# A change to a kernel

A Trainium2 kernel in raw Bass. Each change is traced through the code before it is run; then its result is given, and at the end why.

## The inputs

From the reference program:

~~~python
kernel_name = 'mk_perceiver_d2_seqx_r8_5c90c6'
~~~

The reference program's inputs, by name, type and shape:

~~~text
x: float32 [64, 32, 128]
ctx_1024: float32 [64, 257, 128]
mask_Bx1x1xS2_ff0: float32 [64, 1, 1, 257]
L0_xattn_Wq: float32 [128, 128]
L0_xattn_bq: float32 [128]
L0_xattn_Wk: float32 [128, 128]
L0_xattn_bk: float32 [128]
L0_xattn_Wv: float32 [128, 128]
L0_xattn_bv: float32 [128]
L0_xattn_Wo: float32 [128, 128]
L0_xattn_bo: float32 [128]
L0_attn_phazor: float32 [128, 2]
L0_attn_phazor_init: float32 [128, 2]
L0_attn_last_conv_re: float32 [128]
L0_attn_last_conv_im: float32 [128]
L0_ffn_Wg: float32 [128, 16]
L0_ffn_bg: float32 [16]
L0_ffn_W1: float32 [16, 128, 512]
L0_ffn_b1: float32 [16, 512]
L0_ffn_W2: float32 [16, 512, 128]
L0_ffn_b2: float32 [16, 128]
L1_xattn_Wq: float32 [3, 128, 128]
L1_xattn_bq: float32 [128]
L1_xattn_Wk: float32 [3, 128, 128]
L1_xattn_bk: float32 [128]
L1_xattn_Wv: float32 [3, 128, 128]
L1_xattn_bv: float32 [128]
L1_xattn_Wo: float32 [128, 128]
L1_xattn_bo: float32 [128]
L1_attn_wq: float32 [128, 128]
L1_attn_bq: float32 [128]
L1_attn_wk: float32 [128, 128]
L1_attn_bk: float32 [128]
L1_attn_wv: float32 [128, 128]
L1_attn_bv: float32 [128]
L1_attn_wo: float32 [128, 128]
L1_attn_bo: float32 [128]
L1_ffn_q_w: float32 [1024, 128]
L1_ffn_k_w: float32 [1024, 128]
L1_ffn_v_w: float32 [64, 128, 128]
L1_ffn_o_w: float32 [64, 128, 128]
L1_ffn_sel_v_w: float32 [64, 128]
L1_ffn_sel_o_w: float32 [64, 128]
L1_ffn_route_scale: float32 [1]
~~~

## The kernel

This version passes the check below. Parts that the changes do not touch are left out, as marked.

~~~python
from contextlib import ExitStack
import math
import numpy as np
import concourse.bass as bass
from concourse import mybir
ALU = mybir.AluOpType
ACT = mybir.ActivationFunctionType
F32 = mybir.dt.float32
BF16 = mybir.dt.bfloat16
F32R = mybir.dt.float32r
U32 = mybir.dt.uint32
AX_X = mybir.AxisListType.X
B = 64
L = 32
D = 128
S = 257
NH = 16
DH = D // NH
PT = 128
TPB = PT // L
NT = B // TPB
TOK = B * L
HG = 4
SF = 2
# ... lines 25 to 36 left out
FP = 128
# ... lines 38 to 76 left out
def wait_count(eng, sem, count):
    if isinstance(count, int) and count <= 0:
        return
    eng.wait_ge(sem, count)
def live(i, j, lag, total=B, per=TPB):
    return not isinstance(i, int) or 0 <= per * i + j - lag < total
def live_tile(i, lag):
    return not isinstance(i, int) or 0 <= i - lag < NT
# ... lines 85 to 106 left out
def token_stats(nc, st, dve, x_done, count, x_seen, t):
    dve.wait_ge(x_done, count)
# ... lines 109 to 111 left out
def layer_norm(nc, st, tag, padded=False, products=(), first=False, loads=None, on_group=None, on_scalar=None,
               stats_made=False):
    st.xnT = st.xnT_pad[:, :, 1:L + 1] if padded else st.xnT_flat.rearrange("p (b l) -> p b l", l=L)
    with ExitStack() as ctx:
# ... lines 116 to 125 left out
        with nc.Block() as block:
# ... lines 127 to 166 left out
            def _(act):
# ... lines 168 to 172 left out
                for k in range(NT // G):
                    act.wait_ge(turned, k + 1)
                    nc.scalar.activation(xnT[:, 4 * G * k:4 * G * (k + 1), :],
                                         st.psum[:, k % 2, :].rearrange("p (b l) -> p b l", l=L),
                                         ACT.Copy).then_inc(xnT_done, 1)
# ... lines 178 to 211 left out
def cross_attention_over_queries(nc, st):
    psum, cst, x = st.psum, st.cst, st.x
    qT = st.qT
    with ExitStack() as ctx:
# ... lines 216 to 227 left out
        prob = sb("prob", [PT, 4, SF * NH, L])
# ... lines 229 to 242 left out
        heads = sb("heads", [PT, TPB * L])
# ... lines 244 to 249 left out
        wq, wk, wv, wo = (st.w[n] for n in ("L0_xattn_Wq", "L0_xattn_Wk", "L0_xattn_Wv", "L0_xattn_Wo"))
# ... lines 251 to 264 left out
        with nc.Block() as block:
            @block.sync
            def _(sp):
                sp.dma_start(left_in[:], st.ctx[:, S - 1, :]).then_inc(lload, 16)
# ... lines 269 to 281 left out
            def _(pe):
                pe.wait_ge(lload, 16)
                nc.tensor.transpose(psum[:, 4, 0:B], left_in[:], cst["ident"][0:B, 0:B]).then_inc(lturn, 1)
                pe.wait_ge(lkept, 1)
                nc.tensor.matmul(psum[:, 5, 0:B], wk, leftT[:], start=True, stop=True)
                nc.tensor.matmul(psum[:, 5, B:2 * B], wv, leftT[:], start=True, stop=True).then_inc(lkv, 1)
# ... lines 288 to 298 left out
            def _(dve):
                dve.wait_ge(lturn, 1)
                nc.vector.tensor_copy(leftT[:], psum[:, 4, 0:B]).then_inc(lkept, 1)
                dve.wait_ge(lkv, 1)
                nc.vector.tensor_scalar(klT[:], psum[:, 5, 0:B], bk, None, ALU.add).then_inc(lkv_kept, 1)
                nc.vector.tensor_scalar(vlT[:], psum[:, 5, B:2 * B], bvc, None, ALU.add).then_inc(lkv_kept, 1)
                dve.wait_ge(lkv_kept, 2)
                nc.vector.tensor_tensor(lprod[:], qT[:].rearrange("p (b l) -> p b l", l=L),
                                        klT[:].unsqueeze(2).broadcast_to([PT, B, L]), ALU.mult).then_inc(lprod_done, 1)
# ... lines 308 to 389 left out
        (turned, left_put, ctxT_kept, kT_kept, v_done, v_kept, qbd_done, s_done, top_done, sub_done, exp_done,
         total_done, inv_done, vz_done, pv_done, attn_kept, pairs_done, heads_done, summed_done, o_done, x_done) = map(sem, (
# ... lines 392 to 396 left out
        T_BANK, KV_BANK, O_BANK, A_BANK = 4, 5, 6, 7
        V_AT = SF * PT
        KV, SC, PV, OUT = 1, 2, 4, 2
        with nc.Block() as block:
# ... lines 401 to 411 left out
            def _(pool):
                def step(i):
                    for j in range(TPB):
                        if live(i, j, 0):
# ... lines 416 to 418 left out
                            nc.gpsimd.tensor_copy(ctxT[:, j, S:S + 1], leftT[:, bass.ds(n, 1)]).then_inc(left_put, 1)
                        if live(i, j, KV):
                            n = TPB * i + j - KV
                            wait_count(pool, s_done, n - 1)
                            nc.gpsimd.tensor_tensor(
                                qbd[:, (j - KV) % 2], qT[:, bass.ds(n * L, L)].unsqueeze(1).broadcast_to([PT, NH, L]),
                                cst["head16"].unsqueeze(2).broadcast_to([PT, NH, L]), ALU.mult).then_inc(qbd_done, 1)
# ... lines 426 to 440 left out
                        if j == 1 and live_tile(i, OUT):
                            pool.wait_ge(pairs_done, i - OUT + 1)
                            nc.gpsimd.tensor_tensor(heads[:], pairs[:, 0], pairs[:, 1], ALU.add
                                                    ).then_inc(heads_done, 1)
                            pool.wait_ge(heads_done, i - OUT + 1)
                            wait_count(pool, o_done, i - OUT)
# ... lines 447 to 450 left out
            def _(pe):
                def step(i):
                    for j in range(TPB):
# ... lines 454 to 499 left out
                        if j == 2 and live_tile(i, OUT):
                            t = i - OUT
                            pe.wait_ge(summed_done, t + 1)
                            wait_count(pe, x_done, t)
                            o = psum[:, O_BANK, 0:D]
                            nc.tensor.matmul(o, summed[:], wo, start=True, stop=False)
                            nc.tensor.matmul(o, cst["ones"][0:1, :], st.row["L0_xattn_bo"], start=False, stop=True
                                             ).then_inc(o_done, 1)
                tile_steps(pe, step)
            @block.vector
            def _(dve):
                def step(i):
                    for j in range(TPB):
                        n = TPB * i + j
                        if j == 3 and live_tile(i, OUT):
                            dve.wait_ge(o_done, i - OUT + 1)
                            xt = x[:, bass.ds(i - OUT, 1), :].rearrange("p o d -> p (o d)")
                            nc.vector.tensor_tensor(xt, xt, psum[:, O_BANK, 0:D], ALU.add).then_inc(x_done, 1)
# ... lines 518 to 522 left out
                        if live(i, j, SC + 1):
# ... lines 524 to 526 left out
                            nc.vector.tensor_reduce(total[:, c % 2], prob[:, c], AX_X, ALU.add).then_inc(total_done, 1)
# ... lines 528 to 585 left out
class ContextProjection:
# ... lines 587 to 605 left out
    def project(self, pe, g, j):
        nc, st, n = self.nc, self.st, 4 * g + j
        bank = self.BANKS + 2 * (j % 2)
# ... lines 609 to 617 left out
        for tap in range(3):
            mm = nc.tensor.matmul(st.psum[:, bank + 1, 0:S], st.convw[:, 1, tap, :], self.ctxT[:, j, tap:tap + S],
                                  start=(tap == 0), stop=(tap == 2))
        mm.then_inc(self.k_done, 1)
    def keep(self, act, g, j):
        nc, st, n = self.nc, self.st, 4 * g + j
        bank = self.BANKS + 2 * (j % 2)
        act.wait_ge(self.v_done, n + 1)
        wait_count(act, self.store_done[j], 16 * g)
        nc.scalar.activation(self.v[:, j, :], st.psum[:, bank, 0:SF * D], ACT.Copy).then_inc(self.v_kept, 1)
        act.wait_ge(self.k_done, n + 1)
        nc.scalar.activation(st.ctx_all[:, bass.ds(n, 1), 0:S].rearrange("p o s -> p (o s)"),
                             st.psum[:, bank + 1, 0:S], ACT.Identity, bias=st.col["L1_xattn_bk"]
                             ).then_inc(self.k_kept, 1)
        act.wait_ge(self.v_kept, n + 1)
        act.dma_start(st.v_dram[bass.ds(n, 1)].rearrange("o p d -> p (o d)"), self.v[:, j, :]
# ... lines 634 to 648 left out
def long_convolution(nc, st, ahead):
    x, psum = st.x, st.psum
    with ExitStack() as ctx:
# ... lines 652 to 657 left out
        y = sb("y", [PT, B, L])
        tap_done, turned, x_done = map(sem, ("tap_done", "turned", "x_done"))
        with nc.Block() as block:
# ... lines 661 to 667 left out
            def _(dve):
                nc.vector.scalar_tensor_tensor(y[:], st.xnT, filt[:, 0:1],
                                               past[:].unsqueeze(1).broadcast_to([PT, B, L]),
# ... lines 671 to 675 left out
                for k in range(4):
                    dve.wait_ge(turned, k + 1)
                    xk = x[:, 4 * k:4 * (k + 1), :].rearrange("p t d -> p (t d)")
                    nc.vector.tensor_tensor(xk, xk, psum[:, k, :], ALU.add).then_inc(x_done, 1)
                    dve.wait_ge(x_done, k + 1)
# ... lines 681 to 693 left out
def routed_ffn(nc, st, ahead, once):
    x, xn, psum, cst = st.x, st.xn, st.psum, st.cst
    with ExitStack() as ctx:
# ... lines 697 to 709 left out
        before = sb("before", [PT, 2, NT, NE])
# ... lines 711 to 732 left out
        with nc.Block() as block:
# ... lines 734 to 741 left out
            def _(pe):
                nc.tensor.transpose(psum[:, 2, 0:NE * HC], b1[:], cst["ident"][0:NE * HC, 0:NE * HC]
# ... lines 744 to 748 left out
                nc.tensor.matmul(psum[:, 1, 0:NT * NE], cst["upto"], onehot[:], start=True, stop=False)
                nc.tensor.matmul(psum[:, 1, 0:NT * NE], cst["ones"], before[:, 0], start=False, stop=True
# ... lines 751 to 754 left out
            def _(act):
# ... lines 756 to 758 left out
                nc.scalar.activation(b1T[:], psum[:, 2, 0:NE * HC], ACT.Copy)
                ahead.run(act, ahead.keep, ROUTE_AHEAD)
            @block.vector
            def _(dve):
# ... lines 763 to 775 left out
                counted(nc.vector.scalar_tensor_tensor(cand[:], logit[:], 0.0,
                                                       cst["rank16"].unsqueeze(1).broadcast_to([PT, NT, NE]),
# ... lines 778 to 809 left out
                counted(nc.vector.tensor_tensor(dstf, slot, cst["token_row"], ALU.subtract))
# ... lines 811 to 815 left out
                counted(nc.vector.tensor_tensor(dstf, dstf, cst["token_row"], ALU.add))
# ... lines 817 to 819 left out
            def _(pool):
                pool.wait_ge(dst_done, 1)
                pool.wait_ge(zero_stored, 16)
                for t in range(NT):
                    nc.gpsimd.indirect_dma_start(
                        out=slots, out_offset=bass.IndirectOffsetOnAxis(ap=dst[:, t:t + 1], axis=0),
# ... lines 826 to 832 left out
        is_live = lambda i, j, lag: live(i, j, lag, NE, EB)
# ... lines 834 to 836 left out
        with nc.Block() as block:
            @block.sync
            def _(sp):
                def step(i):
                    for j in range(EB):
                        e = EB * i + j
                        if is_live(i, j, 0):
                            wait_count(sp, turned, e - EB + 1)
                            sp.dma_start(rows[:, j, :], slots[bass.ds(e * CAP, CAP), :]).then_inc(row_in[j], 16)
# ... lines 846 to 849 left out
                            sp.dma_start(b2[:, j, :], st.dram["L0_ffn_b2"][bass.ds(e, 1), :]).then_inc(w_in[j], 16)
# ... lines 851 to 855 left out
            def _(act):
                def step(i):
                    for j in range(EB):
                        e = EB * i + j
                        if is_live(i, j, HL):
# ... lines 861 to 863 left out
                            for k in range(HC):
                                a = nc.scalar.activation(hT[:, c, k, :], psum[:, 1 + c % 2, CAP * k:CAP * (k + 1)],
                                                         ACT.Relu, bias=b1T[:, bass.ds(m * HC + k, 1)])
                            a.then_inc(hT_kept, 1)
                        for k in (2 * j - 1, 2 * j):
                            if live(i, k, 0, 2 * NE, 2 * EB):
# ... lines 870 to 872 left out
            def _(pe):
                def step(i):
                    for j in range(EB):
# ... lines 876 to 890 left out
                        if is_live(i, j, YL):
# ... lines 892 to 897 left out
                            nc.tensor.matmul(psum[:, 3, 0:D], cst["ones"][0:1, :], b2[:, c, :],
# ... lines 899 to 919 left out
            def _(pool):
                def step(i):
                    for j in range(EB):
                        if is_live(i, j, YL):
                            m, c = EB * i + j - YL, (j - YL) % EB
                            pool.wait_ge(y_kept, m + 1)
                            pool.dma_start(answers[bass.ds(m * CAP, CAP), :], y[:, c, :]).then_inc(y_stored[c], 16)
# ... lines 927 to 929 left out
        with nc.Block() as block:
# ... lines 931 to 944 left out
            def _(pool):
                for t in range(NT):
                    nc.gpsimd.indirect_dma_start(
                        out=back[:, t, :], out_offset=None, in_=answers,
                        in_offset=bass.IndirectOffsetOnAxis(ap=src[:, t:t + 1], axis=0)
# ... lines 950 to 965 left out
class ConvAttentionOnce:
    def __init__(self, nc, st, ctx):
        self.nc, self.st = nc, st
        self.mask_dram = nc.dram_tensor("mask_dram", (B, S), F32).ap()
        self.vleft_dram = nc.dram_tensor("vleft_dram", (B, HG, D), F32).ap()
        kept = lambda n, shape, dt=F32: ctx.enter_context(nc.sbuf_tensor("d_" + n, shape, dt))
        self.out_bias = kept("out_bias", [1, D])
    def take_room(self, ctx):
        nc = self.nc
        sb = lambda n, shape, dt=F32: ctx.enter_context(nc.sbuf_tensor("d_" + n, shape, dt))
        self.last_in, self.lastT = sb("last_in", [B, 2, D]), sb("lastT", [PT, 2, B])
        self.vleft = sb("vleft", [B, HG, D])
        self.mask = sb("mask", [B, S])
# ... lines 979 to 983 left out
    def load(self, sp):
        sp.dma_start(self.last_in[:], self.st.ctx[:, S - 2:S, :]).then_inc(self.pre_in, 16)
# ... lines 986 to 995 left out
    def products(self, pe):
        nc, st, psum = self.nc, self.st, self.st.psum
        pe.wait_ge(self.pre_in, 32)
        for r in range(2):
            mm = nc.tensor.transpose(psum[:, 0, B * r:B * (r + 1)], self.last_in[:, r, :], st.cst["ident"][0:B, 0:B])
# ... lines 1001 to 1003 left out
        for r in range(2):
            mm = nc.tensor.matmul(psum[0:B, 1, 0:D], self.lastT[:, r, :], st.convw[:, 2, r, :],
                                  start=(r == 0), stop=(r == 1))
        mm.then_inc(self.vleft_done, 1)
    def vector(self, dve):
        nc, st, psum, cst = self.nc, self.st, self.st.psum, self.st.cst
# ... lines 1010 to 1012 left out
        nc.vector.tensor_copy(self.lastT[:], psum[:, 0, 0:2 * B].rearrange("p (r b) -> p r b", r=2)
                              ).then_inc(self.last_kept, 1)
        dve.wait_ge(self.vleft_done, 1)
        nc.vector.tensor_tensor(self.vleft[:], psum[0:B, 1, 0:D].unsqueeze(1).broadcast_to([B, HG, D]),
                                cst["own_group"][0:B, :].rearrange("p (g d) -> p g d", g=HG), ALU.mult
                                ).then_inc(self.vleft_kept, 1)
        nc.vector.tensor_tensor(self.out_bias[:], psum[0:1, 2, 0:D], st.row["L1_xattn_bo"], ALU.add)
def conv_cross_attention(nc, st, once):
    psum, cst, x, qT = st.psum, st.cst, st.x, st.qT
    with ExitStack() as ctx:
# ... lines 1023 to 1027 left out
        out_bias, wo = once.out_bias, st.w["L1_xattn_Wo"]
        HALF = HG // 2
        vl = sb("vl", [HG, 4, D])
        mask = sb("mask_rows", [PT, 4, S])
        v = sb("v", [PT, 4, SF * D])
        qbd = sb("qbd", [PT, 2, NH, L])
        prob = sb("prob", [PT, 2, HG, S])
        ntop = sb("ntop", [PT, 2, HG])
        total = sb("total", [PT, 2, HG])
        inv = sb("inv", [PT, 2, HG])
        invrep = sb("invrep", [PT, 2, HG, 32])
        pT = sb("pT", [PT, 2, 2, HALF, SF, PT])
        plT = sb("plT", [HG, 2, PT])
        scale = sb("scale", [PT, 2, PT])
        attn = sb("attn", [PT, HG, TPB, L])
        pairs = sb("pairs", [PT, 2, TPB * L])
        heads = sb("heads", [PT, TPB * L])
        load_done = [sem(f"load_done{k}") for k in range(4)]
        (qbd_done, inv_done, invrep_done, turned_l, plT_kept, pv_done, scale_kept, attn_done, pairs_done, heads_done,
         o_done, x_done, x_seen) = map(sem, ("qbd_done", "inv_done", "invrep_done", "turned_l", "plT_kept", "pv_done", "scale_kept",
                       "attn_done", "pairs_done", "heads_done", "o_done", "x_done", "x_seen"))
# ... lines 1049 to 1055 stand in the diff
            @block.sync
            def _(sp):
                def step(i):
                    for j in range(TPB):
                        n = TPB * i + j
                        if live(i, j, 0):
# ... lines 1062 to 1064 left out
                            sp.dma_start(mask[:, j, :], once.mask_dram[bass.ds(n, 1), :].broadcast_to([PT, S])).then_inc(load_done[j], 16)
                steps(sp, step)
            @block.gpsimd
            def _(pool):
                def step(i):
                    for j in range(TPB):
                        n = TPB * i + j
                        if live(i, j, 0):
                            wait_count(pool, s_done[1], n - 1)
                            nc.gpsimd.tensor_tensor(
                                qbd[:, j % 2], qT[:, bass.ds(n * L, L)].unsqueeze(1).broadcast_to([PT, NH, L]),
                                cst["head16"].unsqueeze(2).broadcast_to([PT, NH, L]), ALU.mult).then_inc(qbd_done, 1)
                        if live(i, j, PV):
# ... lines 1078 to 1080 left out
                            nc.gpsimd.tensor_tensor(invrep[:, c], inv[:, c].unsqueeze(2).broadcast_to([PT, HG, 32]),
                                                    cst["own_head"].rearrange("p (g r) -> p g r", g=HG), ALU.mult
# ... lines 1083 to 1085 left out
            def _(pe):
                def step(i):
                    for j in range(TPB):
                        n = TPB * i + j
                        if live(i, j, 0):
                            pe.wait_ge(load_done[j], 48 * (i + 1))
                            pe.wait_ge(qbd_done, n + 1)
                            keys = st.ctx_all[:, bass.ds(n, 1), 0:S].rearrange("p o s -> p (o s)")
                            for a in range(2):
                                wait_count(pe, masked_done[a], n)
                                for g in range(HALF * a, HALF * (a + 1)):
                                    mm = nc.tensor.matmul(
                                        psum[:, g, 0:S], qbd[:, j % 2, HG * g:HG * (g + 1), :].rearrange(
                                            "p h l -> p (h l)"), keys, start=True, stop=True)
                                mm.then_inc(s_done[a], 1)
                        if live(i, j, TL):
                            m, c = n - TL, (j - TL) % 2
                            for a in range(2):
                                pe.wait_ge(exp_done[a], m + 1)
                                wait_count(pe, pT_kept[a], m)
                                for g in range(HALF):
                                    for t in range(SF):
                                        at = PT * (SF * g + t)
                                        mm = nc.tensor.transpose(psum[:, T_BANK + a, at:at + PT],
                                                                 prob[:, c, HALF * a + g, PT * t:PT * (t + 1)],
                                                                 st.ident)
                                mm.then_inc(turned[a], 1)
# ... lines 1113 to 1119 stand in the diff
                                             ).then_inc(o_done, 1)
                        if live(i, j, PV):
                            m, c = n - PV, (j - PV) % 2
                            at = psum[:, A_BANK, 256 * c:256 * c + PT]
                            for a in range(2):
                                pe.wait_ge(pT_kept[a], m + 1)
                            pe.wait_ge(plT_kept, m + 1)
                            if c == 0:
                                wait_count(pe, attn_done, (TPB * i + j - PV) // 2 if isinstance(i, int)
                                           else 2 * i + (j - PV) // 2)
                            nc.tensor.matmul(at, vl[:, (j - PV) % 4, :], plT[:, c, :], start=True, stop=False)
                            for t in range(SF):
                                for g in range(HG):
# ... lines 1133 to 1136 left out
                                        start=False, stop=(t == SF - 1), tile_position=(0, 32 * g))
                            pe.wait_ge(invrep_done, m + 1)
                            nc.tensor.matmul(psum[:, A_BANK, 256 * c + PT:256 * (c + 1)],
                                             invrep[:, c].rearrange("p g r -> p (g r)"), st.ident,
                                             start=True, stop=True).then_inc(pv_done, 1)
# ... lines 1142 to 1150 stand in the diff
            def _(dve):
                def step(i):
                    for j in range(TPB):
                        n = TPB * i + j
                        for a in range(2):
                            if live(i, j, 0):
# ... lines 1157 to 1159 left out
                                half = slice(HALF * a, HALF * (a + 1))
                                dve.wait_ge(s_done[a], n + 1)
                                nc.vector.tensor_tensor(prob[:, j % 2, half], psum[:, half, 0:S], mask[
                                    :, j, :].unsqueeze(1).broadcast_to([PT, HALF, S]), ALU.add
                                    ).then_inc(masked_done[a], 1)
                                dve.wait_ge(masked_done[a], n + 1)
                                wait_count(dve, exp_done[a], n - 1)
                                nc.vector.tensor_reduce(ntop[:, j % 2, half], prob[:, j % 2, half], AX_X, ALU.max,
                                                        negate=True).then_inc(ntop_done[a], 1)
                            if a == 0 and j % 2 == 0 and live(i, j, NORM):
                                m = n - NORM
                                pair = (j - NORM) // 2 % 2
                                count = m // 2 if isinstance(m, int) else 2 * i + (j - NORM) // 2
                                dve.wait_ge(scale_kept, count + 1)
                                if pair == 0:
                                    wait_count(dve, pairs_done, i - 1 if j == 0 else i)
                                both = psum[:, A_BANK, :].rearrange("p (c w) -> p c w", c=2)[:, :, 0:PT]
                                nc.vector.tensor_tensor(
                                    attn[:, :, 2 * pair:2 * pair + 2, :].rearrange("p h b l -> p b h l"),
                                    both.rearrange("p b (h l) -> p b h l", h=HG),
                                    scale[:].rearrange("p b (h l) -> p b h l", h=HG), ALU.mult).then_inc(attn_done, 1)
                            if a == 0 and j == 2 and live_tile(i, 1):
                                dve.wait_ge(attn_done, 2 * i)
                                nc.vector.tensor_tensor(pairs[:], attn[:, 0:2].rearrange("p h b l -> p h (b l)"),
                                                        attn[:, 2:4].rearrange("p h b l -> p h (b l)"), ALU.add
                                                        ).then_inc(pairs_done, 1)
                                dve.wait_ge(pairs_done, i)
                                wait_count(dve, o_done, i - 1)
                                nc.vector.tensor_tensor(heads[:], pairs[:, 0], pairs[:, 1], ALU.add
                                                        ).then_inc(heads_done, 1)
                        if j == 3 and live_tile(i, 1):
                            dve.wait_ge(o_done, i)
                            xt = x[:, bass.ds(i - 1, 1), :].rearrange("p o d -> p (o d)")
                            nc.vector.tensor_tensor(xt, xt, psum[:, O_BANK, 0:D], ALU.add).then_inc(x_done, 1)
                            token_stats(nc, st, dve, x_done, i, x_seen, i - 1)
                        if live(i, j, TL):
                            m, c = n - TL, (j - TL) % 2
                            for a in range(2):
                                dve.wait_ge(exp_done[a], m + 1)
                            wait_count(dve, invrep_done, m - 1)
                            nc.vector.reciprocal(inv[:, c], total[:, c]).then_inc(inv_done, 1)
                            dve.wait_ge(turned[1], m + 1)
                            wait_count(dve, pv_done, m - 1)
# ... lines 1203 to 1206 left out
            def _(act):
                nc.scalar.preload_act_table(ACT.Exp)
                def step(i):
                    for j in range(TPB):
                        n = TPB * i + j
                        if j % 2 == 0 and live(i, j, NORM):
# ... lines 1213 to 1217 left out
                            nc.scalar.activation(scale[:], both, ACT.Copy).then_inc(scale_kept, 1)
                        for a in range(2):
                            if live(i, j, 0):
# ... lines 1221 to 1223 left out
                                for g in range(HALF * a, HALF * (a + 1)):
                                    ins = nc.scalar.activation(prob[:, j % 2, g, :], prob[:, j % 2, g, :], ACT.Exp,
# ... lines 1226 to 1228 left out
                            if a == 0 and live(i, j, TL):
                                m, c = n - TL, (j - TL) % 2
                                act.wait_ge(turned[0], m + 1)
                                wait_count(act, pv_done, m - 1)
                                nc.scalar.activation(pT[:, c, 0].rearrange("p g t k -> p (g t k)"),
                                                     psum[:, T_BANK, :], ACT.Copy).then_inc(pT_kept[0], 1)
# ... lines 1235 to 1241 stand in the diff
def rope_self_attention(nc, st):
    psum, cst, x = st.psum, st.cst, st.x
    q, rk = st.qT, st.xn_flat
    with ExitStack() as ctx:
        sb = lambda n, shape, dt=F32: ctx.enter_context(nc.sbuf_tensor("e_" + n, shape, dt))
        sems = []
# ... lines 1248 to 1251 left out
        out_bias = sb("out_bias", [1, D])
        wq, wk, wv, wo = (st.w["L1_attn_" + n] for n in ("wqT", "wkT", "wvT", "woT"))
# ... lines 1254 to 1259 left out
        with nc.Block() as block:
            @block.tensor
            def _(pe):
                for k in range(8):
                    wait_count(pe, sin_done, k - 3)
                    nc.tensor.matmul(psum[:, k % 4, :], cst["rotate"], raw[:, k // 4, 512 * (k % 4):512 * (k % 4 + 1)],
                                     start=True, stop=True).then_inc(rotated, 1)
                nc.tensor.matmul(psum[0:1, 4, 0:D], st.col["L1_attn_bv"], wo, start=True, stop=True
                                 ).then_inc(bias_done, 1)
            @block.gpsimd
            def _(pool):
                for k, to in enumerate((q[:], rk)):
                    nc.gpsimd.tensor_tensor(by_batch(to), by_batch(raw[:, k]), over_b(cst["cos"], B), ALU.mult
                                            ).then_inc(cos_done, 1)
            @block.vector
            def _(dve):
                for k in range(8):
                    to = (q[:], rk)[k // 4][:, 512 * (k % 4):512 * (k % 4 + 1)]
                    dve.wait_ge(rotated, k + 1)
                    nc.vector.tensor_tensor(by_batch(sin_part[:, k % 2]), by_batch(psum[:, k % 4, :]),
                                            over_b(cst["sin"], 16), ALU.mult).then_inc(sin_done, 1)
# ... lines 1281 to 1284 left out
                nc.vector.tensor_tensor(out_bias[:], psum[0:1, 4, 0:D], st.row["L1_attn_bo"], ALU.add)
# ... lines 1286 to 1289 left out
        prob = sb("prob", [PT, 2, NH, L])
# ... lines 1291 to 1294 left out
        attn = sb("attn", [PT, HG, TPB, L])
        pairs = sb("pairs", [PT, 2, TPB * L])
        heads = sb("heads", [PT, TPB * L])
        (xs_kept, qs_kept, kbd_done, v_done, v_kept, s_done, top_done, sub_done, exp_done, total_done, inv_done,
         norm_done, pT_done, pv_done, attn_kept, o_done, x_done) = map(sem, (
             "xs_kept", "qs_kept", "kbd_done", "v_done", "v_kept", "s_done", "top_done", "sub_done", "exp_done",
             "total_done", "inv_done", "norm_done", "pT_done", "pv_done", "attn_kept", "o_done", "x_done"))
        pv_open, x_seen, pairs_done, heads_done = map(sem, ("pv_open", "x_seen", "pairs_done", "heads_done"))
        V_BANK, A_BANK, O_BANK = 2, 3, 7
        SC, NORM, PV, OUT = 1, 2, 3, 4
        is_live = lambda i, j, lag: live(i, j, lag, NT, 2)
        steps = lambda eng, step: tile_steps(eng, step, 2, 2, NT // 2)
        with nc.Block() as block:
            @block.gpsimd
            def _(pool):
                def step(i):
                    for j in range(2):
                        if is_live(i, j, 0):
                            n = 2 * i + j
                            wait_count(pool, s_done, n - 1)
                            for b in range(TPB):
                                ins = nc.gpsimd.tensor_tensor(
                                    kbd[:, j, b], rk[:, bass.ds(n * PT + b * L, L)].unsqueeze(1).broadcast_to(
                                        [PT, NH, L]),
                                    cst["head16"].unsqueeze(2).broadcast_to([PT, NH, L]), ALU.mult)
# ... lines 1320 to 1322 left out
            def _(pe):
                def step(i):
                    for j in range(2):
# ... lines 1326 to 1339 left out
                        if is_live(i, j, PV):
# ... lines 1341 to 1345 left out
                            for g in range(HG):
# ... lines 1347 to 1353 left out
                        if is_live(i, j, OUT):
                            m = n - OUT
                            pe.wait_ge(heads_done, m + 1)
                            wait_count(pe, x_done, m)
                            o = psum[:, O_BANK, 0:D]
                            nc.tensor.matmul(o, heads[:], wo, start=True, stop=False)
                            nc.tensor.matmul(o, cst["ones"][0:1, :], out_bias[:], start=False, stop=True
                                             ).then_inc(o_done, 1)
                steps(pe, step)
            @block.vector
            def _(dve):
                over_k = lambda a: a.unsqueeze(2).broadcast_to([PT, NH, L])
                def step(i):
                    for j in range(2):
                        n = 2 * i + j
                        if is_live(i, j, SC):
# ... lines 1370 to 1374 left out
                            nc.vector.tensor_tensor(prob[:, c], sc, over_k(top[:]), ALU.subtract).then_inc(sub_done, 1)
                        if is_live(i, j, OUT):
# ... lines 1377 to 1382 left out
                            wait_count(dve, o_done, m)
                            nc.vector.tensor_tensor(heads[:], pairs[:, 0], pairs[:, 1], ALU.add
                                                    ).then_inc(heads_done, 1)
                        if is_live(i, j, NORM):
                            m, c = n - NORM, (j - NORM) % 2
                            dve.wait_ge(exp_done, m + 1)
                            nc.vector.tensor_reduce(total[:], prob[:, c], AX_X, ALU.add).then_inc(total_done, 1)
# ... lines 1390 to 1392 left out
                            nc.vector.tensor_tensor(prob[:, c], prob[:, c], over_k(inv[:]), ALU.mult
# ... lines 1394 to 1396 left out
                            nc.vector.transpose(pT[:, c], prob[:, c].rearrange("p h k -> p (h k)")
                                                ).then_inc(pT_done, 1)
                        if is_live(i, j, OUT):
                            m = n - OUT
                            dve.wait_ge(o_done, m + 1)
                            xt = x[:, bass.ds(m, 1), :].rearrange("p o d -> p (o d)")
                            nc.vector.tensor_tensor(xt, xt, psum[:, O_BANK, 0:D], ALU.add).then_inc(x_done, 1)
                            token_stats(nc, st, dve, x_done, m + 1, x_seen, m)
                steps(dve, step)
            @block.scalar
            def _(act):
                nc.scalar.preload_act_table(ACT.Exp)
                def step(i):
                    for j in range(2):
                        n = 2 * i + j
                        if is_live(i, j, 0):
                            wait_count(act, v_done, n - 1)
                            nc.scalar.activation(xs[:, j], st.xnT_flat[:, bass.ds(n * PT, PT)], ACT.Copy
                                                 ).then_inc(xs_kept, 1)
                            wait_count(act, s_done, n - 1)
                            nc.scalar.activation(qs[:, j], q[:, bass.ds(n * PT, PT)], ACT.Copy).then_inc(qs_kept, 1)
                        if is_live(i, j, SC):
                            m, c = n - SC, (j - SC) % 2
                            act.wait_ge(sub_done, m + 1)
                            nc.scalar.activation(prob[:, c], prob[:, c], ACT.Exp).then_inc(exp_done, 1)
                            act.wait_ge(v_done, m + 1)
                            wait_count(act, pv_done, m - 1)
                            nc.scalar.activation(v[:, c], psum[:, V_BANK, 0:D], ACT.Copy).then_inc(v_kept, 1)
                        if is_live(i, j, PV):
# ... lines 1426 to 1428 left out
                            for h in range(HG):
                                ins = nc.scalar.activation(attn[:, h], psum[:, A_BANK:A_BANK + TPB, L * h:L * (h + 1)],
                                                           ACT.Copy, scale=cst["head4"][:, h:h + 1])
# ... lines 1432 to 1434 left out
def switch_head_ffn(nc, st):
    psum, cst, x = st.psum, st.cst, st.x
    with ExitStack() as ctx:
# ... lines 1438 to 1490 left out
        prob = st.spare_consts[:, 8 * FP:8 * FP + FH * L].rearrange("p (h l) -> p h l", l=L)
# ... lines 1492 to 1505 left out
        (zeroed, xs_kept, qk_done, qk_kept, s_done, top_done, sub_done, exp_done, total_done,
         inv_done, norm_done, pT_done, pbd_done, v_done, v_scaled, v_half, v_quarter, v_kept, c_done, c_kept, xs_lo_kept, c_lo_kept,
         o_done, o_weighed, pair_done, x_done) = map(sem, (
             "zeroed", "xs_kept", "qk_done", "qk_kept", "s_done", "top_done", "sub_done",
             "exp_done", "total_done", "inv_done", "norm_done", "pT_done", "pbd_done", "v_done", "v_scaled", "v_half",
             "v_quarter", "v_kept", "c_done", "c_kept", "xs_lo_kept", "c_lo_kept", "o_done", "o_weighed", "pair_done", "x_done"))
        V_BANK, O_BANK, QK_BANK, C_BANK = 0, 2, 4, 6
# ... lines 1513 to 1521 left out
        is_live = lambda i, k, lag: live(i, k, lag, TOTAL, PER)
        steps = lambda eng, step: tile_steps(eng, step, 1, 1, NT // 2)
        with nc.Block() as block:
# ... lines 1525 to 1530 left out
            def _(pe):
                def step(i):
                    for k in range(PER):
# ... lines 1534 to 1554 left out
                        if is_live(i, k, 0):
# ... lines 1556 to 1559 left out
                            xt = st.xnT_flat[:, bass.ds((2 * i + k // FH) * PT, PT)]
                            nc.tensor.matmul(psum[:, QK_BANK, 0:PT], qw[:, FP * h:FP * (h + 1)], xt,
                                             start=True, stop=True)
                            nc.tensor.matmul(psum[:, QK_BANK, PT:2 * PT], kw[:, FP * h:FP * (h + 1)], xt,
# ... lines 1564 to 1576 left out
                        if is_live(i, k, OL):
# ... lines 1578 to 1582 left out
                            for f in range(2):
                                wait_count(pe, o_weighed, FE * (n - 1) + 4 * (f + 1))
                                multiply_split(psum[:, O_BANK + f, :], cT_hi[:, c], cT_lo[:, c], FH + h, f
                                               ).then_inc(o_done, 1)
                steps(pe, step)
            @block.scalar
            def _(act):
                nc.scalar.preload_act_table(ACT.Exp)
                def step(i):
                    for k in range(PER):
                        s = PER * i + k
                        if is_live(i, k, CL):
                            n = s - CL
                            act.wait_ge(c_done, n + 1)
                            wait_count(act, o_done, 2 * (n - 1))
                            nc.scalar.activation(cT_hi[:, (k - CL) % 2], psum[:, C_BANK, 0:PT], ACT.Copy
                                                 ).then_inc(c_kept, 1)
                        if is_live(i, k, VL):
# ... lines 1601 to 1605 left out
                            for f in range(2):
                                act.wait_ge(v_done, 2 * n + f + 1)
                                for e in range(4 * f, 4 * (f + 1)):
                                    a = nc.scalar.activation(scaled[:, (k - VL) % 2, e, :],
                                                             psum[:, V_BANK + f, FP * (e % 4):FP * (e % 4 + 1)],
                                                             ACT.Copy, scale=gate[:, (k - VL) // FH % 2, FE * h + e:FE * h + e + 1])
                                a.then_inc(v_scaled, 1)
                        if is_live(i, k, 0):
                            act.wait_ge(qk_done, s + 1)
                            wait_count(act, s_done, s - 1)
                            nc.scalar.activation(qk[:, k % 2].rearrange("p a t -> p (a t)"),
                                                 psum[:, QK_BANK, 0:2 * PT], ACT.Copy).then_inc(qk_kept, 1)
                        if k % FH == 1 and is_live(i, k, FH + 1):
                            t = 2 * i + (k - FH - 1) // FH
                            act.wait_ge(sub_done, t + 1)
                            nc.scalar.activation(prob, prob, ACT.Exp, scale=SCALE).then_inc(exp_done, 1)
                        if k % FH == 2 and is_live(i, k, FH + 2):
# ... lines 1623 to 1627 left out
                            for b in range(TPB):
                                nc.scalar.activation(pbd[32 * b:32 * (b + 1), par, :, L * b:L * (b + 1)],
                                                     pT[32 * b:32 * (b + 1)], ACT.Copy).then_inc(pbd_done, 1)
                        if k % FH == XL and is_live(i, k, XL):
                            t = 2 * i + k // FH
                            wait_count(act, v_done, 2 * FH * (t - 1))
                            nc.scalar.activation(xs_hi[:, k // FH], st.xnT_flat[:, bass.ds(t * PT, PT)], ACT.Copy
                                                 ).then_inc(xs_kept, 1)
                        if isinstance(i, int) and i == 0:
                            act.wait_ge(chunk_in[k % 2], 16 * (k // 2 + 1))
                            nc.scalar.activation(w_hi[:, k], whole[k % 2], ACT.Copy).then_inc(hi_done, 1)
# ... lines 1639 to 1661 left out
            def _(dve):
                over_k = lambda a: a.unsqueeze(2).broadcast_to([PT, FH, L])
                over_e = lambda a: a.unsqueeze(2).broadcast_to([PT, RH, FE])
                rank = cst["rank8"].unsqueeze(1).broadcast_to([PT, RH, FE])
# ... lines 1666 to 1719 left out
                def step(i):
                    for k in range(PER):
                        s = PER * i + k
                        if is_live(i, k, CL):
                            n, c = s - CL, (k - CL) % 2
                            dve.wait_ge(c_kept, n + 1)
                            wait_count(dve, o_done, 2 * (n - 1))
                            nc.vector.tensor_tensor(cT_lo[:, c], psum[:, C_BANK, 0:PT], cT_hi[:, c], ALU.subtract
                                                    ).then_inc(c_lo_kept, 1)
                        if k % FH == 1 and is_live(i, k, FH + 1):
# ... lines 1730 to 1736 left out
                            nc.vector.tensor_tensor(prob, sc, over_k(top[:]), ALU.subtract).then_inc(sub_done, 1)
                        if is_live(i, k, OL):
                            n, h = s - OL, (k - OL) % FH
                            t = 2 * i + (k - OL) // FH
                            for f in range(2):
                                dve.wait_ge(o_done, 2 * n + f + 1)
# ... lines 1743 to 1753 left out
                            if h == FH - 1:
                                dve.wait_ge(o_weighed, FE * (n + 1))
                                wait_count(dve, x_done, t)
# ... lines 1757 to 1762 left out
                                xt = x[:, bass.ds(t, 1), :].rearrange("p o d -> p (o d)")
                                nc.vector.tensor_tensor(xt, xt, pair[:, 0], ALU.add).then_inc(x_done, 1)
                        if k % FH == 1 and is_live(i, k, FH + 1):
                            t = 2 * i + (k - FH - 1) // FH
                            dve.wait_ge(exp_done, t + 1)
                            nc.vector.tensor_reduce(total[:], prob, AX_X, ALU.add).then_inc(total_done, 1)
# ... lines 1769 to 1771 left out
                            nc.vector.tensor_tensor(prob, prob, over_k(inv[:]), ALU.mult).then_inc(norm_done, 1)
                            dve.wait_ge(norm_done, t + 1)
                            wait_count(dve, pbd_done, 4 * t)
                            nc.vector.transpose(pT[:].rearrange("p h k -> p (h k)"),
                                                prob.rearrange("p h k -> p (h k)")).then_inc(pT_done, 1)
# ... lines 1777 to 1819 left out
        st.psum = ctx.enter_context(nc.psum_tensor("psum", [PT, 8, 512], F32))
        consts = sb("consts", [PT, CONST_COLS])
        st.cst = {n: consts[:, a:b] for n, (a, b) in CONST_AT.items()}
# ... lines 1823 to 1925 left out
~~~

## The check

Each version is built for the chip and then run in the instruction-level simulator with its race detector on. The run must end, and the outputs must be finite and agree with the reference within bounds. A version can fail by a data race, a semaphore race, a deadlock, NaN or inf, wrong values, a read of memory that it has not written, or a refusal by the build. The simulator fills memory that was never written with NaN and refuses most reads of bytes that still belong to an earlier tile.

## Change 1, to the kernel above

~~~diff
--- before.py
+++ after.py
@@ -1049,7 +1049,7 @@
         s_done, masked_done, ntop_done, exp_done, turned, pT_kept = (
             [sem(f"{n}{a}") for a in range(2)] for n in ("s_done", "masked_done", "ntop_done", "exp_done", "turned", "pT_kept"))
         T_BANK, A_BANK, O_BANK = 4, 6, 7
-        LEFT_AT = PT
+        L_BANK, LEFT_AT = 0, 3 * PT
         TL, PV, NORM = 1, 2, 3
         steps = lambda eng, step: tile_steps(eng, step, 2, 1)
         with nc.Block() as block:
@@ -1113,7 +1113,7 @@
                         if j == 3 and live_tile(i, 1):
                             t = i - 1
                             pe.wait_ge(heads_done, t + 1)
-                            wait_count(pe, plT_kept, n - TL if live(i, j, TL) else B)
+                            wait_count(pe, x_done, t)
                             o = psum[:, O_BANK, 0:D]
                             nc.tensor.matmul(o, heads[:], wo, start=True, stop=False)
                             nc.tensor.matmul(o, cst["ones"][0:1, :], out_bias[:], start=False, stop=True
@@ -1142,9 +1142,7 @@
                         if live(i, j, TL):
                             m, c = n - TL, (j - TL) % 2
                             wait_count(pe, plT_kept, m)
-                            if j == 3:
-                                wait_count(pe, x_done, i)
-                            nc.tensor.transpose(psum[0:HG, O_BANK, LEFT_AT:LEFT_AT + PT], prob[:, c, :, S - 1],
+                            nc.tensor.transpose(psum[0:HG, L_BANK, LEFT_AT:LEFT_AT + PT], prob[:, c, :, S - 1],
                                                 st.ident).then_inc(turned_l, 1)
                 steps(pe, step)
             @block.vector
@@ -1235,7 +1233,7 @@
                         if live(i, j, TL):
                             m, c = n - TL, (j - TL) % 2
                             act.wait_ge(turned_l, m + 1)
-                            nc.scalar.activation(plT[:, c, :], psum[0:HG, O_BANK, LEFT_AT:LEFT_AT + PT], ACT.Copy
+                            nc.scalar.activation(plT[:, c, :], psum[0:HG, L_BANK, LEFT_AT:LEFT_AT + PT], ACT.Copy
                                                  ).then_inc(plT_kept, 1)
                 steps(act, step)
         clear_counts(nc, sems)
~~~

### Trace

1. The hunks in order.
- Names: `LEFT_AT = PT` becomes `L_BANK, LEFT_AT = 0, 3 * PT`, so the left column's transposed scores move to PSUM bank 0, fp32 columns 384..511.
- PE output projection: its wait on `plT_kept` becomes `wait_count(pe, x_done, t)`.
- PE left transpose: the j == 3 wait `wait_count(pe, x_done, i)` goes, and the output is now `psum[0:HG, L_BANK, 384:512]`.
- ACT copy to `plT`: it reads the new place.

2. Bytes and shape. 384 + 128 = 512 fp32, exactly the end of the 2 KiB bank. The output covers partitions 0..3, written from `prob[:, c, :, S - 1]` with `st.ident`, as before. Bank 0 also holds the scores of g = 0, `psum[:, g, 0:S]`, columns 0..256. Columns 257..383 separate the two, so no byte is shared, and the operands stay legal.

3. Output projection. Does `x_done >= t` protect bank 7? At i = 1, t = 0 and nothing is waited for. At i = 5, t = 4, PE waits for 4 increments, so DVE's add for tile 3 has finished reading bank 7. The left transpose no longer lives there, so the dropped `plT_kept` wait has nothing left to guard in bank 7. DVE's own `dve.wait_ge(o_done, i)` covers the read. Bank 7 is sound.

4. Does the left transpose still wait for its own buffer? `wait_count(pe, plT_kept, m)` stands: before writing item m, ACT has copied items 0..m-1 out. ACT's `act.wait_ge(turned_l, m + 1)` orders the read after the write. The transposed bytes themselves are ordered.

5. Bank 0 as a whole. The Trainium skill's PSUM page states that two different engines touching one bank × 32-partition quadrant at once raise `PSUM_COLLISION`, disjoint columns and pairs of reads included. Partitions 0..3 lie in quadrant 0, which the scores (all 128 partitions) also occupy. So every PE, ACT and DVE access to bank 0 needs ordering, regardless of column.

6. ACT's read against PE's next scores. Take n = 5 (i = 1, j = 1). The last PE instruction of the step transposes m = 4 into bank 0 and raises `turned_l` to 5. ACT then reads bank 0 to make `plT_kept` 5. PE goes on to n = 6: it waits on `load_done[2]` >= 96, `qbd_done` >= 7, and `masked_done[0]` >= 6, then issues the g = 0 matmul into bank 0. Does any of these imply `plT_kept` >= 5? `load_done` comes from DMAs. `qbd_done` comes from the pool after `s_done[1]` >= 5, long past. `masked_done[0]` = 6 is DVE's add for n = 5, which needs `s_done[0]` >= 6 and `mask`. None passes through ACT's copy. The first later wait on it is in PV, `pe.wait_ge(plT_kept, m + 1)`, after the scores are issued. So the PE write to bank 0 and the ACT read of bank 0 are unordered.

7. PE's transpose against DVE's mask add. At n = 5, `s_done[0]` = 6 releases DVE to read `psum[:, 0:2, 0:S]`. PE's waits before its left transpose of m = 4 are `exp_done[a]` >= 5, `pT_kept` of earlier items, `plT_kept`, and `invrep_done` >= 4. All concern items 4 or older; `masked_done[0]` >= 6 is absent until step n = 6. This pair is unordered too, though much PE work lies between.

8. The first trip, n = 0, has no TL. At n = 1 the transpose for m = 0 is followed by the scores of n = 2, guarded by `masked_done[0]` >= 2 only. The gap therefore opens with the first item. At the last, m = 63, no scores follow, so ACT's read has no later PE writer in this loop.

9. Comparison with the old placement: in bank 7, the removed waits `plT_kept` before `o` and `x_done` before the transpose were exactly the two orderings for a shared bank. Bank 0 received no counterparts.

10. Deadlock: waits were only weakened. `x_done >= t` with t = i - 1 concerns an earlier tile, whose DVE add depends on an earlier `o_done`, so no cycle forms.

11. Weighing: the values and bytes hold, but bank 0 is accessed by PE and ACT, and by PE and DVE, with nothing ordering them, from n = 1 on. The ACT read directly following the transpose, beside the next scores matmul, is the most exposed pair. The forecast is a PSUM bank conflict reported as a data race.

Verdict before the run: it fails with a data race (chance of passing: 7 in 100).

### Result

The version failed with a data race.

~~~text
PsumBankConflict: PSUM bank conflict (core 0): PE WRITE(psum) and the earlier DVE READ(psum) both use PSUM bank 0, partitions 0-31, and nothing orders them: the earlier instruction is DVE instruction #620 and engine PE is only synchronized with DVE instructions through #619.
Prior Instruction I-4764 : DVE TensorTensor wait:S[d_s_done0]>=2 out=[dt.float32@d_prob_set+1028:[[2056, 128], [1, 514]]] in=[dt.float32@psum_set:[[4096, 128], [512, 2], [1, 257]], dt.float32@d_mask_rows_set+257:[[1028, 128], [0, 2], [1, 257]]] op=AluOpType.add  update:S[d_masked_done0]++1
Current Instruction I-4279 :  PE Matmult out=[dt.float32@psum_set+384:[[4096, 4], [1, 128]]] in=[dt.float32@consts_set:[[1820, 128], [1, 128]], dt.float32@d_prob_set+256:[[2056, 128], [257, 4]]] start_tensor_calc=True stop_tensor_calc=True is_transpose=True tile_size=(128, 32) tile_position=(0, 0)  update:S[d_turned_l]++1
~~~

## Trying a fix

Step 7 found this. DVE #620, waiting for `d_s_done0` >= 2, is the mask add of n = 1; the PE write at `psum_set+384` transposes m = 0. Step 6's gap, ACT's copy against the next scores, needs its own wait.

~~~diff
--- before.py
+++ after.py
@@ -1090,4 +1090,5 @@
                         if live(i, j, 0):
                             pe.wait_ge(load_done[j], 48 * (i + 1))
+                            wait_count(pe, plT_kept, n - 1)
                             pe.wait_ge(qbd_done, n + 1)
                             keys = st.ctx_all[:, bass.ds(n, 1), 0:S].rearrange("p o s -> p (o s)")
@@ -1143,4 +1144,5 @@
                             m, c = n - TL, (j - TL) % 2
                             wait_count(pe, plT_kept, m)
+                            wait_count(pe, masked_done[0], n + 1 if live(i, j, 0) else B)
                             nc.tensor.transpose(psum[0:HG, L_BANK, LEFT_AT:LEFT_AT + PT], prob[:, c, :, S - 1],
                                                 st.ident).then_inc(turned_l, 1)
~~~

PE now waits for item n's mask add before the transpose, and for ACT's copy of item n - 2 before the scores of n; DVE's later read follows those scores. The risk is deadlock: the add precedes DVE's other work of its step, the copy belongs to ACT's previous step, and at n = 64 the count stays at `B` = 64. Left-out waits likely point backwards as well, so a pass is probable. Chance of passing: 90 in 100.

The patched version passed the check.

The run confirms that with both waits the check reports no conflict and no deadlock; by the printed code it is the `masked_done[0]` wait that orders the reported pair. The patched version was not run on a chip. It keeps the left transpose in bank 0 and cures the fault. The `plT_kept` wait, for step 6's pair, was not tested alone. Given up are the overlaps in bank 0 themselves: item n's mask add with the left transpose of item n - 1, and ACT's copy of that item with the scores of n + 1. The forecast's "likely" rests on left-out waits.

## Why change 1 failed

The deciding rule is the Trainium skill's PSUM page: engines are kept apart by bank × 32-partition quadrant, not by address. Before the change the left transpose and its copy used bank 7, where no scores land; there `x_done` and `plT_kept` ordered it against the projection. If the accesses overlap on a chip, that page gives `PSUM_COLLISION` and mostly wrong data for the read. Not run on a chip.

The trace in hindsight. The forecast was right. Step 7 decided it. Its n = 5 example is the reported pair four steps later. Step 7's list of waits is short: before the scores of n = 5 PE also waits for `load_done[1]` >= 96, `qbd_done` >= 6 and `masked_done[a]` >= 5. The first two concern item 5, but none of them waits for DVE's add of item 5, so the finding stands.

Step 8 is false in "guarded by `masked_done[0]` >= 2 only": the scores of n = 2 also wait for `load_done[2]` >= 48 and `qbd_done` >= 3. Neither depends on ACT's copy of item 0 in the printed lines, so the finding stands.

Step 6's pair, ACT's copy against the next scores, is ordered by no printed wait, but some lines are left out and no run shows it alone. The patched version orders it with the `plT_kept` wait before the scores. Step 11 ranked that pair as most exposed; the message names the DVE pair.

To carry over. When a PSUM result moves into unused columns of another bank, list every engine that touches that bank × quadrant and find what orders each pair of accesses by two different engines, directly or through other waits; disjoint columns give no protection, and waits that guarded the old bank may leave pairs in the new one unordered.
